# A change to a kernel

A Trainium2 kernel in raw Bass. Each change is traced through the code before it is run; then its result is given, and at the end why.

## The inputs

From the reference program:

~~~python
kernel_name = 'mk_seq_preln_d1_jaxref_r4_9ed6d1'
_drawn_inputs = setup_inputs
def setup_inputs(seed: int=0):
    np.random.seed(seed)
    _w = jnp.asarray
    def _L0_attn_setup():
        import jax, jax.numpy as jnp
        import numpy as np
        DIM = 256
        HEADS = 16
        DIM_HEAD = 64
        DIM_INNER = HEADS * DIM_HEAD
        def rms_norm(x, gamma):
            eps = 1e-12
            norm = jnp.maximum(jnp.linalg.norm(x, axis=-1, keepdims=True), eps)
            return x / norm * x.shape[-1] ** 0.5 * (gamma + 1.0)
        key = jax.random.key(seed)
        k1, k2, k3 = jax.random.split(key, 3)
        x = jax.random.normal(k1, (2, 512, DIM), dtype=jnp.float32)
        gamma = jnp.zeros((DIM,), dtype=jnp.float32)
        w_qkv = jax.random.normal(k2, (DIM, DIM_INNER * 3), dtype=jnp.float32) * DIM ** (-0.5)
        w_out = jax.random.normal(k3, (DIM_INNER, DIM), dtype=jnp.float32) * DIM_INNER ** (-0.5)
        return {'x': x, 'gamma': gamma, 'w_qkv': w_qkv, 'w_out': w_out}
    _L0_attn_in = _L0_attn_setup()
    def _L0_ffn_setup():
        import jax, jax.numpy as jnp
        import numpy as np
        NUM_EXPERTS = 8
        TOP_K = 2
        key = jax.random.key(seed)
        ks = jax.random.split(key, 4)
        B, S, H, F = (4, 1024, 256, 1024)
        x = jax.random.normal(ks[0], (B, S, H), dtype=jnp.float32)
        router_w = jax.random.normal(ks[1], (H, NUM_EXPERTS), dtype=jnp.float32) * 0.02
        w1 = jax.random.normal(ks[2], (H, F), dtype=jnp.float32) * 0.02
        b1 = jnp.zeros((F,), dtype=jnp.float32)
        w2 = jax.random.normal(ks[3], (F, H), dtype=jnp.float32) * 0.02
        b2 = jnp.zeros((H,), dtype=jnp.float32)
        return {'x': x, 'router_w': router_w, 'w1': w1, 'b1': b1, 'w2': w2, 'b2': b2}
    _L0_ffn_in = _L0_ffn_setup()
    _d = {'L0_attn_x': _L0_attn_in['x'], 'L0_attn_gamma': _L0_attn_in['gamma'], 'L0_attn_w_qkv': _L0_attn_in['w_qkv'], 'L0_attn_w_out': _L0_attn_in['w_out'], 'L0_ffn_router_w': _L0_ffn_in['router_w'], 'L0_ffn_w1': _L0_ffn_in['w1'], 'L0_ffn_b1': _L0_ffn_in['b1'], 'L0_ffn_w2': _L0_ffn_in['w2'], 'L0_ffn_b2': _L0_ffn_in['b2']}
    _x0 = _d['L0_attn_x']
    _d['L0_attn_x'] = jax.random.normal(jax.random.fold_in(jax.random.key(seed), 1), (8, 512, 256), dtype=_x0.dtype)
    del _x0
    return _d
def setup_inputs(seed=0):
    import zlib
    import numpy as np
    out = dict(_drawn_inputs(seed))
    spreads = {'L0_attn_gamma': (0.0, 0.416), 'L0_ffn_b1': (0.0, 0.1), 'L0_ffn_b2': (0.0, 0.1)}
    factors = {'L0_ffn_router_w': 8.0}
    for name, (base, spread) in spreads.items():
        noise = np.random.default_rng([zlib.crc32(name.encode()), seed]).standard_normal(out[name].shape)
        drawn = base * np.exp(spread * noise) if base else spread * noise
        out[name] = jnp.asarray(drawn.astype(out[name].dtype))
    for name, factor in factors.items():
        out[name] = (out[name] * factor).astype(out[name].dtype)
    return out
~~~

## The kernel

This version passes the check below. Parts that the changes do not touch are left out, as marked.

~~~python
from contextlib import ExitStack
import concourse.bass as bass
from concourse import mybir
F32 = mybir.dt.float32
F32R = mybir.dt.float32r
ALU = mybir.AluOpType
ACT = mybir.ActivationFunctionType
AX = mybir.AxisListType
P = 128
B, SEQ, D = 8, 512, 256
HEADS, DH = 16, 64
INNER = HEADS * DH
FF = 1024
EXPERTS = 8
TT = SEQ // P
KT = D // P
FT = FF // P
PAIRS = HEADS // 2
NPAIR = B * PAIRS
# ... lines 20 to 28 left out
LAST_LN_SLOT = NUNIT
SPLIT_STEP = 13
FIRST_STEP = -10
LAST_STEP = NUNIT // 2 + 1
STEPS = NUNIT // 2
SPB_STEPS = SPB // 2
FIRST_SLOT = LN_SLOT - SPB
LAST_SLOT = NUNIT + 3
# ... lines 37 to 46 stand in the diff
PS_DOWN = (5, 6, 4, 7)
PS_LAST_OUT = (3, 1)
def odd_banks(step):
    return PS_PT[0] if (step + 1) // 2 % 2 else PS_PT[1]
def even_banks(step):
    return PS_PT[0] + PS_PT[1] - odd_banks(step)
def tile_banks(n):
    return odd_banks((n + 3) // 2) if n % 2 else even_banks((n + 2) // 2)
def value_bank(pair, h):
    step = 2 * pair + 3
    return even_banks(step) if h else odd_banks(step) + 1
def plan_aux():
    plan, index, bank_of = {}, {}, []
    for step in range(FIRST_STEP, LAST_STEP + 1):
        blocks = []
        if step == -4:
            blocks += [(7, "xt", 0), (8, "xt", 1)]
# ... lines 64 to 79 left out
        for place, *task in sorted(blocks):
            index[tuple(task)] = len(index)
            by_place = {1: odd_banks(step), 2: PS_SCORE[0], 3: odd_banks(step) + 1}
            bank_of.append(PS_FIRST[tuple(task)] if tuple(task) in PS_FIRST else by_place[place])
            plan.setdefault(step, []).append((index[tuple(task)], place, *task))
    last_out = []
    for part in range(2):
        task = ("out", NPAIR // 2 - 1, part)
        index[task] = len(index)
        bank_of.append(PS_LAST_OUT[part])
        last_out.append((index[task], 0, *task))
    return plan, index, bank_of, last_out
# ... lines 92 to 98 stand in the diff
    x1_dram = nc.dram_tensor("x1_scratch", (B, P, TT, D), F32, kind="Internal").ap()
    wqkv_v = w_qkv.rearrange("(k p) n -> p k n", p=P)
    wout_v = w_out.rearrange("(k p) n -> p k n", p=P)
    w1_v = w1.rearrange("(k p) n -> p k n", p=P)
    w2_v = w2.rearrange("(k p) n -> p k n", p=P)
    rw_v = router_w.rearrange("(k p) e -> p k e", p=P)
    with ExitStack() as ctx:
        def sb(name, shape, dt, scope=ctx):
            return scope.enter_context(nc.sbuf_tensor(name, shape, dt))
        def sem(name):
            return ctx.enter_context(nc.semaphore(name))
        ps = ctx.enter_context(nc.psum_tensor("ps", [P, 8, 512], F32))
        wbig_parts = sb("wbig", [P, 2, KT * 3 * INNER], F32R)
        wbig = [wbig_parts[:, 0, :], wbig_parts[:, 1, :]]
        wqkv = [w[:, :].rearrange("p (k n) -> p k n", k=KT) for w in wbig]
        w1s = [w[:, 0:KT * FF].rearrange("p (k n) -> p k n", k=KT) for w in wbig]
        w2_both = wbig_parts[:, :, KT * FF:KT * FF + FT * D].rearrange("p i (k n) -> p k i n", k=FT)
        w2s = [w[:, KT * FF:KT * FF + FT * D].rearrange("p (k n) -> p k n", k=FT) for w in wbig]
        identity = sb("identity", [P, P], F32)
        gain = sb("gain", [P, KT], F32)
        gamma_sb = sb("gamma_sb", [P, KT], F32)
        b1_sb = sb("b1_sb", [P, FT], F32)
        rw_sb = sb("rw_sb", [P, KT, EXPERTS], F32)
        rw_parts = sb("rw_parts", [P, KT, 2 * EXPERTS], F32R)
# ... lines 123 to 130 left out
        xn = sb("xn", [P, TT, D], F32)
        xblocks = sb("xblocks", [P, TT, D], F32)
        xT = [sb("xT_hi", [P, KT, SEQ], F32R), sb("xT_lo", [P, KT, SEQ], F32R)]
        QL, QH, KH, KL = range(4)
        nat = sb("nat", [P, 2, 4, SEQ], F32R)
# ... lines 136 to 142 left out
        halves_out = sb("halves_out", [P, 2, SEQ], F32, att)
        att_hi_v = sb("att_hi_v", [P, SEQ], F32, att)
        att_lo_v = sb("att_lo_v", [P, SEQ], F32, att)
        NATT = 3
        attT = [sb("attT_hi", [P, NATT, SEQ], F32R, att), sb("attT_lo", [P, NATT, SEQ], F32R, att)]
# ... lines 148 to 152 left out
        xn_by_block = xn[:, :, :].rearrange("p t d -> p (t d)").rearrange(
            "p (c k t j) -> p c k t j", c=P // QUAD, k=KT, t=TT)
        xn_turned = xn[:, :, :].rearrange("p t d -> p (t d)").rearrange("p (g k q) -> p k g q", g=P // QUAD, k=KT)
        f_xT = [(xT[0], nat[:, 0, 0:2]), (xT[1], nat[:, 0, 2:4])]
        f_h = [prob[:, 1, 0:SEQ], prob[:, 1, SEQ:2 * SEQ], prob[:, 0, 0:SEQ]]
# ... lines 158 to 164 left out
        r_blocks = sb("r_blocks", [QUAD, SEQ // QUAD, QUAD], F32, ffn)
# ... lines 166 to 176 left out
        r_pair = sb("r_pair", [P, TT, 2], F32, ffn)
        r_weight = sb("r_weight", [P, 2, TT], F32, ffn)
        ffn.close()
        s_const = sem("const_loaded")
        s_router = sem("router_weights_loaded")
        s_b2 = sem("b2_loaded")
        s_x_first = [sem(f"first_x_loaded{i}") for i in range(TT)]
        s_x = sem("x_loaded")
# ... lines 185 to 193 stand in the diff
        s_wload = [sem(f"weights_loaded{i}") for i in range(3)]
        s_warm = sem("warm_operand_set")
        s_whi = sem("weights_hi")
        s_wlo = sem("weights_lo")
        s_wlo_pool = sem("weights_lo_pool")
        s_half = sem("exponents_set")
        s_dve = sem("dve_step")
        s_var = sem("variance_ready")
        s_pow = sem("powers_ready")
        s_xn_first = sem("first_xn_tile_ready")
# ... lines 204 to 224 left out
        s_auxhi = sem("aux_hi_done")
        s_aux = sem("aux_block_done")
# ... lines 227 to 248 left out
        def aux_bank(block_no):
            return bank_of[block_no]
        def done_no(*task):
            return other_tasks.index(task) + 1
# ... lines 253 to 258 left out
        N_CONST = 2
        N_CHUNKS = 12
        wqkv_parts = [w[:, :].rearrange("p (k c n) -> p k c n", k=KT, c=3) for w in wbig]
# ... lines 262 to 265 left out
        def weight_chunk(i):
# ... lines 267 to 269 left out
            if i < 8:
                c = slice((i - 6) * 4, (i - 6) * 4 + 4)
# ... lines 272 to 274 left out
            c = slice((i - 10) * 4, (i - 10) * 4 + 4)
# ... lines 276 to 278 left out
        loads_of = [KT] * 6 + [1] * (N_CHUNKS - 6)
# ... lines 280 to 284 left out
        first_stage = [v[:, :].rearrange("p (k c n) -> p k c n", k=KT, c=2) for v in (att_hi_v, att_lo_v)]
        first_stage.append(xres[:, 0:2, :])
# ... lines 287 to 289 left out
        first_parts = [[first_columns(g, w[:, :].rearrange("p (k c n) -> p k c n", k=KT, c=3)) for w in wbig]
                       for g in range(3)]
        def weight_stage(i):
            whole = (wstage[:, :], xn[:, :, :].rearrange("p t d -> p (t d)"),
# ... lines 294 to 296 left out
            if i % 2 == 0:
                return whole.rearrange("p (k c n) -> p k c n", k=KT, c=2)
            return whole[:, 0:KT * 2 * P].rearrange("p (k n) -> p k n", k=KT)
# ... lines 300 to 306 left out
        def load_weight(sp, i):
            if nth_in_stage[i]:
                wait_weight_split(sp, max(j for j in range(i) if stage_of[j] == stage_of[i]))
            elif stage_of[i] == 1:
                sp.wait_ge(s_auxfull, aux_index[("xt", KT - 1)] + 1)
# ... lines 312 to 314 left out
            for k in range(KT):
                sp.dma_start(weight_stage(i)[:, k], weight_chunk(i)[0][:, k]).then_inc(s_wload[stage_of[i]], 16)
        def weight_slots(slot):
            return slot_of_chunks.get(slot, [])
        def ln_task(slot):
            if slot < FIRST_SLOT + SPB // 2:
                return (0, slot - FIRST_SLOT) if 0 <= slot - FIRST_SLOT < 9 else None
            b, rel = divmod(slot, SPB)
# ... lines 323 to 334 left out
        def halves_of(pair):
            first = 2 * pair % NHALF
            return (slice(0, 3, 2), True) if first == 2 else (slice(first, first + 2), False)
        def pair_tokens(pair, tile):
            tile = (tile + 2) % TT if halves_of(pair)[1] else tile
            return slice(tile * P, (tile + 1) * P)
        def turned_blocks(step):
            return [block for block in aux_of(step)[1] if block[2] == "xt"]
        def late_blocks(step):
            return [block for block in aux_at.get(step, [])
                    if block[1:3] == (3, "k") or block[1] > 3 and block[2] != "xt"]
# ... lines 346 to 353 left out
        def bank_blocks(bank):
            return ps[:, bank, :].rearrange("p (a q) -> p a q", a=2 * TT)
        def two_bank_blocks(bank):
            return ps[:, bank:bank + 2, :].rearrange("p r (a q) -> p a r q", a=2 * TT)
        @block.sync
        def _(sp):
            for t in range(TT):
                sp.dma_start(xin[:, t, :], x_v[0][:, t, :]).then_inc(s_x_first[t], 16)
            sp.dma_start(identity[:, :], ident).then_inc(s_const, 16)
            sp.dma_start(gamma_sb[:, :], gamma_cols).then_inc(s_const, 16)
            for g in range(3):
                for k in range(KT):
                    sp.dma_start(first_stage[g][:, k], first_source[g][:, k]).then_inc(s_first_load[g], 16)
# ... lines 367 to 369 left out
            for k in range(KT):
# ... lines 371 to 387 left out
            def spread_input(m):
                sp.wait_ge(s_stored, 16 * m)
                by_column = blocks_dram[m - 1].rearrange("(g j) c n -> c j g n", g=P // QUAD)
                for c in range(P // QUAD):
                    sp.dma_start(xn[c * QUAD:(c + 1) * QUAD], by_column[c]).then_inc(s_spread, 16)
            def load_x1(c):
                sp.dma_start(f_x1[c % 2], x1_dram[c]).then_inc(s_fx1[c % 2], 16)
            for slot in range(FIRST_SLOT, LAST_SLOT + 1):
                b, rel = divmod(slot, SPB)
                if slot == UP_SLOT + 1:
                    sp.wait_ge(s_pt, 2 * NUNIT - 2)
                    load_x1(0)
                if rel == 24:
                    if b + 1 == 0:
                        sp.wait_ge(s_xn_first, TT)
# ... lines 403 to 407 left out
                pair = (slot - 7) // 4
                if slot == LAST_SLOT:
# ... lines 410 to 412 left out
                if rel % 4 == 3 and 0 <= pair < NPAIR:
                    regroup(pair)
                if rel == 23 and 0 <= b < B:
                    spread_input(b + 1)
                if rel == 13 and 1 <= b < B:
                    sp.wait_ge(s_added, added_no(4 * b - 1, 1))
                    sp.dma_start(x1_dram[b - 1], xres[:, :, :]).then_inc(s_x1, 16)
                if rel == 14 and 0 <= b < B:
# ... lines 421 to 427 stand in the diff
                for i in weight_slots(slot - 1):
                    if 3 < i + 1 < N_CHUNKS:
                        load_weight(sp, i + 1)
            def spread_logits(c):
                sp.wait_ge(s_flt, c + 1)
                if c >= 1:
                    sp.wait_ge(s_frs, c)
                blocks = r_blocks[:, :, 0:2 * EXPERTS].rearrange("p (t g) e -> p g t e", t=TT)
                for g in range(P // QUAD):
                    sp.dma_start(r_parts[g * QUAD:(g + 1) * QUAD], blocks[:, g]).then_inc(s_frt, 16)
            def store_out(c, part):
                pieces = 2 if c == B - 1 and part == 1 else 1
                for i in range(pieces):
                    sp.wait_ge(s_fo, 2 * c + part + 1 + i)
                    tiles = slice(2 * part + i, 2 * part + i + 2 // pieces)
# ... lines 443 to 469 left out
        @block.tensor
        def _(pe):
            def products(dst, stationary, moving, first, last):
                terms = [(0, 0), (1, 0), (0, 1)]
                for n, (i, j) in enumerate(terms):
                    ins = pe.matmul(dst, stationary[i], moving[j], start=first and n == 0,
                                    stop=last and n == len(terms) - 1)
                return ins
# ... lines 478 to 484 stand in the diff
                if n == 1:
                    pe.wait_ge(s_aux, done_no("q", 0))
                if n >= 2:
                    pe.wait_ge(s_exp, 2 * (n - 2) + 2)
                if n % 2 == 0:
                    for block in aux_of(n // 2 - 1)[0]:
                        if block[1:3] == (2, "out"):
                            pe.wait_ge(s_added, added_no(*block[3:]))
                q0 = tile * P
                part = nat[:, pair % 2]
                for q_part, k_part in ((QH, KH), (QL, KH)):
                    if n == 0 and q_part == QL:
                        pe.wait_ge(s_q_first, 1)
                    for h in range(2):
                        rows = slice(h * DH, (h + 1) * DH)
                        pe.matmul(ps[:, PS_SCORE[n % 2] + h, :], part[rows, q_part, q0:q0 + P], part[rows, k_part, :],
                                  start=q_part == QH, stop=False)
                if n == 0:
                    pe.wait_ge(s_aux, done_no("k", 0))
                for h in range(2):
                    rows = slice(h * DH, (h + 1) * DH)
                    pe.matmul(ps[:, PS_SCORE[n % 2] + h, :], part[rows, QH, q0:q0 + P], part[rows, KL, :],
                              start=False, stop=True).then_inc(s_score, 1)
            def transpose_prob(n):
                bank = tile_banks(n)
# ... lines 510 to 512 left out
                if step % 2:
                    if n % 2 and n >= 3:
                        pe.wait_ge(s_ptlo, 2 * (n - 1) + 2)
                    elif n >= 2:
                        if projected:
                            pe.wait_ge(s_aux, done_no(*projected[-1]))
# ... lines 519 to 522 left out
                else:
                    if n == 1:
                        pe.wait_ge(s_aux, done_no("v", 0, 1))
                    elif n % 2 and projected:
                        pe.wait_ge(s_aux, done_no(*projected[-1]))
# ... lines 528 to 531 left out
                for a in range(2 * TT):
                    if a % TT == 0:
                        pe.wait_ge(s_prob, 2 * n + a // TT + 1)
                    for r in range(2):
                        rows = slice(r * DH, (r + 1) * DH)
                        ins = pe.transpose(ps[:, bank + r, a * DH:(a + 1) * DH],
                                           prob[rows, n % NPROB, a * P:(a + 1) * P], identity[rows, rows])
                        if a == 2 * TT - 1:
                            ins.then_inc(s_pt, 1)
            def weighted_values(pair):
                quad = pair // 2
                pe.wait_ge(s_aux, done_no("v", quad, 1))
                for h in range(2):
                    pe.wait_ge(s_ptlo, 2 * min(TT * pair + TT + h, NUNIT))
                    if pair == NPAIR - 1:
                        pe.wait_ge(s_added, added_no(NPAIR // 2 - 2, 1))
                    for part in range(2):
                        for k in range(TT):
                            ins = pe.matmul(ps[:, value_bank(pair, h), :], vbuf[:, quad % 2, k, pair % 2 * 2 + h, :],
                                            pT[part][:, halves_of(pair)[0], h * TT + k, :],
# ... lines 552 to 569 stand in the diff
                base = INNER + pair % PAIRS * P
                if pair in (2, 4, 6):
                    wait_weight_split(pe, pair - 2)
                products(ps[:, aux_bank(block_no), :], [w[:, 0, base:base + P] for w in wqkv],
                         [v[:, 0, :] for v in xT], True, False)
                pe.matmul(ps[:, aux_bank(block_no), :], wqkv[0][:, 1, base:base + P], xT[0][:, 1, :],
                          start=False, stop=False)
# ... lines 577 to 583 stand in the diff
                    pe.wait_ge(s_exp, 2 * (2 * step) + 1)
# ... lines 585 to 614 stand in the diff
                            ins = pe.matmul(bank, wqkv[0][:, 1, base:base + P], xT[1][:, 1, :], start=False, stop=True)
                        else:
                            for k in range(KT):
                                ins = products(bank, [w[:, k, base:base + P] for w in wqkv],
                                               [v[:, k, :] for v in xT], k == 0, k == KT - 1)
                elif kind == "v":
# ... lines 621 to 627 stand in the diff
                        c = (2 * part + t) * P
                        for k in range(KT):
                            ins = products(bank[:, t * D:(t + 1) * D], [v[:, k, c:c + P] for v in xT],
                                           [w[:, k, base:base + 4 * DH] for w in wqkv], k == 0, k == KT - 1)
                elif kind == "out":
                    quarter, part = args
                    wait_weight_split(pe, 6 if quarter < 2 else 7)
                    if part == 0:
                        pe.wait_ge(s_att, 2 * quarter + 2)
                    for i in range(2):
                        for pair in (2 * quarter, 2 * quarter + 1):
                            ins = products(bank[:, i * D:(i + 1) * D],
# ... lines 640 to 642 left out
            def last_outs():
                pe.wait_ge(s_gelu, FT)
                pe.wait_ge(s_att, NPAIR)
                for block_no, _, _, _, part in last_out:
                    for i in range(2):
                        for pair in (NPAIR - 2, NPAIR - 1):
                            ins = products(ps[:, aux_bank(block_no), i * D:(i + 1) * D],
# ... lines 650 to 657 left out
            def route(c):
# ... lines 659 to 663 left out
                for k in range(KT):
                    for part in range(2):
                        ins = pe.matmul(ps[0:2 * EXPERTS, PS_ROUTER, :], rw_parts[:, k, :],
                                        f_xT[part][c % 2][:, k, :], start=k == 0 and part == 0,
                                        stop=k == KT - 1 and part == 1)
                ins.then_inc(s_frm, 1)
            def up(c, f):
# ... lines 671 to 679 left out
                for k in range(KT):
                    ins = products(ps[:, PS_UP[n % 2], :], [w[:, k, f * P:(f + 1) * P] for w in w1s],
                                   [v[c % 2][:, k, :] for v in f_xT], k == 0, k == KT - 1)
                ins.then_inc(s_up, 1)
            def down(c, tile):
# ... lines 685 to 687 left out
                bank = ps[:, down_bank(c, tile), :]
                tokens = [[hidden(i, f)[:, tile * P:(tile + 1) * P] for f in range(FT)] for i in range(2)]
                if by_parts(c, tile):
                    for f in range(FT - 1):
                        if tile == 0:
                            pe.wait_ge(s_hhi, c * FT + f + 1)
                        pe.matmul(bank, tokens[0][f], w2_both[:, f], start=f == 0, stop=False)
                    for f in range(FT):
                        if tile == 0:
                            pe.wait_ge(s_hlo, c * FT + f + 1)
                        pe.matmul(bank[:, 0:D], tokens[1][f], w2s[0][:, f, :], start=False, stop=False)
                    ins = pe.matmul(bank, tokens[0][FT - 1], w2_both[:, FT - 1], start=False, stop=True)
                else:
                    for f in range(FT):
                        ins = products(bank[:, 0:D], [v[f] for v in tokens], [w[:, f, :] for w in w2s],
# ... lines 703 to 705 left out
            def keep_warm(count):
                for n in range(count):
                    pe.matmul(ps[:, PS_SCORE[1], :], pT[0][:, 0, 0, 0:P], pT[0][:, 0, 0:2, :], start=True, stop=True)
            SCORE_TILES = {1: (4,), 2: (5,), STEPS - 1: (NUNIT - 1,)}
            pe.wait_ge(s_warm, 1)
            for step in range(FIRST_STEP, LAST_STEP + 1):
                keep_warm(WARM.get(step, 0))
# ... lines 713 to 759 left out
        @block.scalar
        def _(act):
            def aux_hi(block_no, place, kind, *args):
                if kind == "out":
                    return
                if (kind, *args) == ("q", 0):
                    act.wait_ge(s_q_first_full, 1)
                else:
# ... lines 768 to 776 stand in the diff
                        act.wait_ge(s_score, 2 * TT * (pair - 1))
                    start = P if pair == 0 else 0
                    if start:
                        act.activation(nat[:, 0, QH, 0:start], ps[:, PS_Q_FIRST, 0:start], ACT.Copy, scale=SCALE)\
                            .then_inc(s_q_first_hi, 1)
                        act.wait_ge(s_auxfull, block_no + 1)
                    ins = act.activation(nat[:, pair % 2, QH, start:], bank[:, start:], ACT.Copy, scale=SCALE)
                elif kind == "k":
                    pair, = args
                    ins = act.activation(nat[:, pair % 2, KH, :], bank, ACT.Copy)
                elif kind == "v":
                    quad, part = args
                    if part == 0 and quad >= 2:
                        act.wait_ge(s_pv, 4 * (quad - 1))
                    for t in range(2):
                        ins = act.activation(v_slots(quad, 2 * part + t)[:, :, 0::3, :],
                                             bank[:, t * D:(t + 1) * D].rearrange("p (g h d) -> p g h d", g=2, h=2),
                                             ACT.Copy)
                ins.then_inc(s_auxhi, 1)
            def x2_hi(c):
                act.wait_ge(s_spread, N_SPREAD * (B + c))
                act.activation(by_group(f_xT[0][c % 2]), xn_turned, ACT.Copy).then_inc(s_fxthi, 1)
            def transposed_hi(n):
                t = n // 2
                act.wait_ge(s_pt, 2 * n + 2)
                if n % 2 == 0:
                    if t >= NHALF:
                        act.wait_ge(s_pv, 2 * ((t - NHALF) // 2) + 2)
                    act.activation(even_tile(n)[0], two_bank_blocks(tile_banks(n)), ACT.Copy).then_inc(s_pthi, 2)
                    return
                for r in range(2):
                    act.activation(odd_tiles(n)[r][0], bank_blocks(tile_banks(n) + r), ACT.Copy).then_inc(s_pthi, 1)
            def exp(n):
# ... lines 810 to 812 left out
                for j in range(2):
                    act.activation(prob[:, n % NPROB, j * SEQ:(j + 1) * SEQ],
                                   ps[:, PS_SCORE[n % 2] + j, :], ACT.Exp,
                                   bias=negmax[:, n % 4, j:j + 1], accum_out=rowsum[:, n % 4, j:j + 1])\
                        .then_inc(s_exp, 1)
            def copy_halves(pair, h):
# ... lines 819 to 821 left out
                act.activation(halves_out[:, h, :], ps[:, value_bank(pair, h), :], ACT.Copy).then_inc(s_halves, 1)
            def gelu(n):
# ... lines 824 to 826 left out
                act.activation(f_h[n % 3], ps[:, PS_UP[n % 2], :], ACT.Gelu_apprx_tanh,
                               bias=b1_sb[:, n % FT:n % FT + 1]).then_inc(s_gelu, 1)
            def split_weights(slot):
                for g in {FIRST_SLOT + 2: (0,), -7: (1, 2)}.get(slot, ()):
                    act.wait_ge(s_first_load[g], 16 * KT)
                    act.activation(first_parts[g][0], first_stage[g], ACT.Copy).then_inc(s_first_hi, 1)
                for i in weight_slots(slot):
                    if i not in POOL_HI:
                        split_weight(i)
            def split_weight(i):
                wait_weight_loaded(act, i)
                act.activation(weight_chunk(i)[1][0], weight_stage(i), ACT.Copy).then_inc(s_whi, 1)
            for step in range(FIRST_STEP, LAST_STEP + 1):
# ... lines 840 to 882 left out
                if c == 0:
                    router_exp(0)
                if c + 1 < B:
                    router_exp(c + 1)
        @block.gpsimd
        def _(pool):
            pool.memset(halves[:, :], -0.5).then_inc(s_half, 1)
            pool.wait_ge(s_half, 1)
# ... lines 891 to 896 stand in the diff
                c, f = divmod(n, FT)
                pool.wait_ge(s_gelu, n + 1)
                if c == 0 and f in (0, TT):
                    pool.wait_ge(s_pv, 2 * NPAIR - 2 if f == 0 else 2 * NPAIR)
                if c >= 1 and f == 0:
                    pool.wait_ge(s_down, 2 * c)
                pool.tensor_scalar(hidden(0, f), f_h[n % 3], 1.0, 1.0, ALU.mult, ALU.mult)\
                    .then_inc(s_hhi, 1)
            def split_weight(i):
                hi_part, lo_part = weight_chunk(i)[1]
                if i in POOL_HI:
                    wait_weight_loaded(pool, i)
                    if i >= 8:
                        pool.wait_ge(s_auxfull, aux_index[("qk"[i - 8], NPAIR - 1)] + 1)
                    times(hi_part, weight_stage(i), 1.0).then_inc(s_whi, 1)
                pool.wait_ge(s_whi, i + 1)
                pool.tensor_tensor(lo_part, weight_stage(i), hi_part, ALU.subtract).then_inc(s_wlo_pool, 1)
            def normalise_prob(n):
                pool.wait_ge(s_inv, n + 1)
                for j in range(2):
                    p = prob[:, n % NPROB, j * SEQ:(j + 1) * SEQ]
                    times(p, p, rowinv[:, n % 4, j:j + 1]).then_inc(s_prob, 1)
            def attention_out(pair):
                pool.wait_ge(s_merge, 64 * (pair + 1))
                pool.tensor_tensor(att_hi_v[:, :], att_hi_v[:, :], att_lo_v[:, :], ALU.add).then_inc(s_head, 1)
                pool.wait_ge(s_head, pair + 1)
                if pair >= NATT:
                    pool.wait_ge(s_auxfull, aux_index[("out", (pair - NATT) // 2, 1)] + 1)
                times(attT[0][:, pair % NATT, :], att_hi_v[:, :], 1.0).then_inc(s_atthi, 1)
                pool.wait_ge(s_atthi, pair + 1)
                pool.tensor_tensor(attT[1][:, pair % NATT, :], att_hi_v[:, :], attT[0][:, pair % NATT, :],
                                   ALU.subtract).then_inc(s_att, 1)
            def input_hi(m):
                pool.wait_ge(s_spread, N_SPREAD * m)
                pool.wait_ge(s_auxfull, aux_index[("v", 4 * m - 1, 1)] + 1)
                for k in range(KT):
                    times(by_group(xT[0])[:, k], xn_turned[:, k], gain[:, k:k + 1] if m < B else 1.0).then_inc(s_xhi, 1)
# ... lines 934 to 943 stand in the diff
                if 2 * step - 1 == LAST_LN_SLOT + 1:
# ... lines 945 to 951 stand in the diff
                    split_weight(8)
                if step == STEPS - 2:
                    split_weight(9)
                if split_step(step):
                    input_hi(split_step(step))
                if 0 <= 2 * step < NUNIT:
                    normalise_prob(2 * step)
                if pair_at(step - 1) is not None:
                    attention_out(pair_at(step - 1))
                for slot in (2 * step, 2 * step + 1):
                    for i in weight_slots(slot):
                        if i in POOL_CHUNKS and i < 8:
                            split_weight(i)
                    if slot in HIDDEN_SLOTS:
                        hidden_hi(HIDDEN_SLOTS.index(slot))
# ... lines 967 to 975 left out
        def _(dve):
# ... lines 977 to 982 left out
            def statistics_step(src, t, first, last, variance, op):
                ins = dve.bn_stats(ln_stats[:, t, :], src)
                if t == last:
# ... lines 986 to 989 left out
                    tiles = slice(first, last + 1)
# ... lines 991 to 993 left out
            def normalise_by_block(t):
                return normalise(xn_by_block[:, :, :, t, :],
                                 xin[:, t, :].rearrange("p (k c j) -> p c k j", k=KT, c=P // QUAD), t)
            def normalise(dst, src, t):
                return dve.tensor_scalar(dst, src, ln_mv[:, t, 0:1], ln_scale[:, t:t + 1], ALU.subtract, ALU.mult)
            def lo(dst, full, hi, scale=None):
                if scale is None:
                    return dve.tensor_tensor(dst, full, hi, ALU.subtract)
                return dve.scalar_tensor_tensor(dst, full, scale, hi, ALU.mult, ALU.subtract)
            def aux_done(block_no, place, kind, *args):
                bank = ps[:, aux_bank(block_no), :]
                if kind == "out":
                    quarter, part = args
                    dve.wait_ge(s_auxfull, block_no + 1)
                    if quarter % 4 == 0:
                        dve.wait_ge(s_xres, 16 * (quarter // 4 + 1))
                    else:
                        dve.wait_ge(s_added, added_no(quarter - 1, part))
                    tiles = slice(2 * part, 2 * part + 2)
# ... lines 1013 to 1026 stand in the diff
                    ins = lo(part[:, QL, start:], bank[:, start:], part[:, QH, start:], SCALE)
                elif kind == "k":
                    part = nat[:, args[0] % 2]
                    ins = lo(part[:, KL, :], bank, part[:, KH, :])
                else:
                    quad, part = args
                    for t in range(2):
                        slots = v_slots(quad, 2 * part + t)
                        ins = lo(slots[:, :, 1:3, :],
                                 bank[:, t * D:(t + 1) * D].rearrange("p (g h d) -> p g h d", g=2, h=2),
                                 slots[:, :, 0::3, :])
                ins.then_inc(s_aux, 1)
            def wait_input(m):
                dve.wait_ge(s_x, 16 * (P // QUAD) * m)
            def turn_input(half):
                places = slice(2 * half, 2 * half + 2)
                dve.transpose(xblocks[:, places, :].rearrange("p c n -> p (c n)"),
                              xn[:, places, :].rearrange("p c n -> p (c n)")).then_inc(s_blocks, 1)
            def input_lo(m):
                for k in range(KT):
                    dve.wait_ge(s_xhi, KT * (m - 1) + k + 1)
                    ins = lo(by_group(xT[1])[:, k], xn_turned[:, k], by_group(xT[0])[:, k], gain[:, k:k + 1] if m < B else None)
                ins.then_inc(s_xlo, 1)
            def ffn_stats(c, t):
                if t == 0:
                    wait_input(B + c)
                statistics_step(xin[:, t, :], t, 0, TT - 1, LN_EPS, ALU.add)
# ... lines 1054 to 1059 left out
            def ffn_split(c):
                dve.wait_ge(s_fxthi, c)
                lo(by_group(f_xT[1][c % 2]), xn_turned, by_group(f_xT[0][c % 2])).then_inc(s_fxtlo, 1)
            def transposed_lo(n):
                if n % 2 == 0:
                    hi_part, lo_part = even_tile(n)
                    dve.wait_ge(s_pthi, 2 * n + 2)
                    lo(lo_part, two_bank_blocks(tile_banks(n)), hi_part).then_inc(s_ptlo, 2)
                    return
                for r in range(2):
                    hi_part, lo_part = odd_tiles(n)[r]
                    dve.wait_ge(s_pthi, 2 * n + r + 1)
                    lo(lo_part, bank_blocks(tile_banks(n) + r), hi_part).then_inc(s_ptlo, 1)
            def row_max(n):
                dve.wait_ge(s_score, 2 * n + 2)
                dve.tensor_reduce(negmax[:, n % 4, :], ps[:, PS_SCORE[n % 2]:PS_SCORE[n % 2] + 2, :],
                                  AX.X, ALU.max, negate=True).then_inc(s_max, 1)
            def row_inverse(n):
                dve.wait_ge(s_exp, 2 * n + 2)
                dve.reciprocal(rowinv[:, n % 4, :], rowsum[:, n % 4, :]).then_inc(s_inv, 1)
            def hidden_lo(n):
                dve.wait_ge(s_hhi, n + 1)
                lo(hidden(1, n % FT), f_h[n % 3], hidden(0, n % FT)).then_inc(s_hlo, 1)
            def weight_lo(i):
                dve.wait_ge(s_whi, i + 1)
# ... lines 1085 to 1093 stand in the diff
                if slot == LAST_LN_SLOT + 2:
                    ffn_normalise(1)
                if slot == LAST_LN_SLOT + 3:
                    turn_input(0)
                    turn_input(1)
                if slot in HIDDEN_SLOTS:
                    hidden_lo(HIDDEN_SLOTS.index(slot))
                task = ln_task(slot)
                if task:
                    b, step = task
# ... lines 1104 to 1114 left out
                    elif step == 10 and b == B:
                        dve.wait_ge(s_router, 16 * (KT + 1))
                        link(dve.tensor_copy(rw_parts[:, :, 0:EXPERTS], rw_sb[:, :, :]))
                        link(lo(rw_parts[:, :, EXPERTS:], rw_sb[:, :, :], rw_parts[:, :, 0:EXPERTS]))
                    elif step in (9, 13) and b >= 1:
                        dve.wait_ge(s_xn, b)
                        turn_input((step - 9) // 4)
                    elif step in (6, 8):
                        dve.wait_ge(s_pow, (step - 6) // 2 + 1 if b == 0 else b + 2)
                        if step == 6 and b == 1:
                            wait_weight_split(dve, 3)
                        for t in (step - 6, step - 5):
                            ins = normalise_by_block(t) if b else normalise(xn[:, t, :], xb[:, t, :], t)
                            if b == 0:
# ... lines 1129 to 1137 stand in the diff
                if step == 1:
                    row_max(2)
                    aux_done(*late_blocks(0)[0])
                    row_max(3)
                    row_inverse(2)
                    for block_of_aux in late_blocks(0)[1:]:
                        aux_done(*block_of_aux)
                    transposed_lo(0)
# ... lines 1146 to 1174 left out
            def turn_logits(c):
# ... lines 1176 to 1178 left out
                dve.transpose(r_blocks[:, :, :].rearrange("p j e -> p (j e)"), ps[0:QUAD, PS_ROUTER, :])\
                    .then_inc(s_flt, 1)
            def routing_shift(c):
                dve.wait_ge(s_frt, 16 * (P // QUAD) * (c + 1))
                link(dve.tensor_tensor(r_logit[:, :, :], r_parts[:, :, 0:EXPERTS], r_parts[:, :, EXPERTS:], ALU.add))
                link(dve.tensor_reduce(r_max[:, :], r_logit[:, :, :], AX.X, ALU.max))
                dve.tensor_tensor(r_shift[:, :, :], r_logit[:, :, :],
                                  r_max[:, :].unsqueeze(2).broadcast_to((P, TT, EXPERTS)),
                                  ALU.subtract).then_inc(s_frs, 1)
            def routing_weight(c):
# ... lines 1189 to 1191 left out
                link(dve.tensor_tensor(r_prob[:, :, :], r_exp[:, :, :],
                                       r_inv[:, :].unsqueeze(2).broadcast_to((P, TT, EXPERTS)), ALU.mult))
# ... lines 1194 to 1196 left out
                link(dve.tensor_tensor(r_tsum[:, :], r_top[:, :, 0], r_top[:, :, 1], ALU.add))
                link(dve.reciprocal(r_tinv[:, :], r_tsum[:, :]))
                link(dve.tensor_tensor(r_pair[:, :, :], r_top[:, :, 0:2],
                                       r_tinv[:, :].unsqueeze(2).broadcast_to((P, TT, 2)), ALU.mult))
                link(dve.tensor_tensor(r_weight[:, c % 2, :], r_pair[:, :, 0], r_pair[:, :, 1], ALU.add))
            def base(c):
# ... lines 1203 to 1207 left out
                for tile in range(TT):
                    ins = dve.scalar_tensor_tensor(f_o[:, c % 2, tile, :], b2_sb[:, :],
                                                   r_weight[:, c % 2, tile:tile + 1],
                                                   f_x1[c % 2][:, tile, :], ALU.mult, ALU.add)
                ins.then_inc(s_base, 1)
            def finish(c, part):
                dve.wait_ge(s_base, c + 1)
                dve.wait_ge(s_down, 2 * c + part + 1)
                for tile in (2 * part, 2 * part + 1):
                    if not by_parts(c, tile):
                        dve.wait_ge(s_down, 2 * c + 3)
                    for half in range(2 if by_parts(c, tile) else 1):
                        ins = dve.scalar_tensor_tensor(f_o[:, c % 2, tile, :],
                                                       ps[:, down_bank(c, tile), half * D:(half + 1) * D],
                                                       r_weight[:, c % 2, tile:tile + 1],
                                                       f_o[:, c % 2, tile, :], ALU.mult, ALU.add)
                        if half == 0 and by_parts(c, tile):
# ... lines 1225 to 1227 left out
            for c in range(B):
# ... lines 1229 to 1239 left out
                if c >= 1:
                    base(c)
                if c == 0:
# ... lines 1243 to 1245 left out
                    base(0)
# ... lines 1247 to 1267 left out
def kernel(**inputs):
# ... lines 1269 to 1272 left out
    arrays = {
        "x": get("L0_attn_x"),
        "gamma_cols": np.ascontiguousarray(get("L0_attn_gamma").reshape(KT, P).T),
# ... lines 1276 to 1286 left out
    args = [nc.dram_tensor(k, v.shape, mybir.dt.from_np(v.dtype), kind="ExternalInput").ap()
            for k, v in arrays.items()]
    out = nc.dram_tensor("out_y", (B, SEQ, D), F32, kind="ExternalOutput").ap()
    layer_kernel(nc, *args, out)
    result = run_bass_kernel_spmd(nc, [arrays], core_ids=[0])
    return result.results[0]["out_y"]
~~~

## The check

Each version is built for the chip and then run in the instruction-level simulator with its race detector on. The run must end, and the outputs must be finite and agree with the reference within bounds. A version can fail by a data race, a semaphore race, a deadlock, NaN or inf, wrong values, a read of memory that it has not written, or a refusal by the build. The simulator fills memory that was never written with NaN and refuses most reads of bytes that still belong to an earlier tile. The race detector takes semaphore waits and drains, with what follows from them, as order. Queue order serves between TensorE's matmuls and transposes, except in the row-tile case below; on another engine it does not order a compute instruction's write after an earlier compute instruction's read, whatever the distance. It also counts as data races, when nothing orders them, two engines on one PSUM bank and 32-partition quadrant, reads included; two matmuls from different row tiles of one tiling mode into one bank and quadrant; and two Pool instructions in which different Q7 cores both read or both write the same 16 partitions, the cores being counted from each operand's start partition. A wait on an engine's compute instruction covers its earlier compute instructions. Most reads of SBUF or PSUM bytes last written under another tensor's name are refused, padding included.

## Change 1, to the kernel above

~~~diff
--- before.py
+++ after.py
@@ -37,10 +37,11 @@
 UP_SLOT = NUNIT
 TAIL_UPS = 4
 QUAD = 32
-WARM = {FIRST_STEP: 12, -3: 1}
+WARM = {FIRST_STEP: 12}
 PS_SCORE = (0, 2)
 PS_PT = (4, 6)
-PS_FIRST = {("xt", 0): 6, ("xt", 1): 7, ("k", 0): 4, ("q", 0): 6, ("q", 1): 4, ("k", 1): 5, ("v", 0, 0): 4, ("v", 0, 1): 5}
+PS_XT = ((0, 1), (7, 3))
+PS_FIRST = {("xt", 0): 0, ("xt", 1): 7, ("k", 0): 4, ("q", 0): 6, ("q", 1): 4, ("k", 1): 5, ("v", 0, 0): 4, ("v", 0, 1): 5}
 PS_Q_FIRST = 5
 PS_UP = (0, 1)
 PS_ROUTER = 2
@@ -92,7 +93,7 @@
 def layer_kernel(nc, x, gamma_cols, w_qkv, w_out, router_w, w1, b1_cols, w2, b2_rows, ident, out):
     aux_at, aux_index, bank_of, last_out = plan_aux()
     out_tasks = [task for task in aux_index if task[0] == "out"]
-    other_tasks = [task for task in aux_index if task[0] != "out"]
+    other_tasks = [task for task in aux_index if task[0] not in ("out", "xt")]
     x_v = x.rearrange("b (p t) d -> b p t d", t=TT)
     out_v = out.rearrange("b (p t) d -> b p t d", t=TT)
     blocks_dram = nc.dram_tensor("blocks_scratch", (2 * B - 1, P, TT, D), F32, kind="Internal").ap()
@@ -185,9 +186,10 @@
         s_xres = sem("residual_loaded")
         s_first_load = [sem(f"first_columns_loaded{g}") for g in range(3)]
         s_first_hi = sem("first_columns_hi")
-        s_first_lo = sem("first_columns_lo")
         s_first_lo_pool = sem("first_columns_lo_pool")
         s_gain = sem("gain_ready")
+        s_xt_hi = sem("first_xT_hi_half_ready")
+        s_xt_lo = sem("first_xT_lo_half_ready")
         s_q_first_full = sem("first_query_tile_in_psum")
         s_q_first_hi = sem("first_query_tile_hi")
         s_q_first = sem("first_query_tile_done")
@@ -421,7 +423,7 @@
                     if b >= 1:
                         sp.wait_ge(s_x1, 16 * b)
                     else:
-                        sp.wait_ge(s_first_lo_pool, 2)
+                        sp.wait_ge(s_first_lo_pool, 3)
                     sp.dma_start(xres[:, :, :], x_v[b]).then_inc(s_xres, 16)
                 if rel == 20 and 0 <= b < B:
                     store_blocks(b + 1)
@@ -478,7 +480,7 @@
             def scores(n):
                 pair, tile = divmod(n, TT)
                 if n == 0:
-                    pe.wait_ge(s_auxhi, aux_index[("k", 0)] + 1)
+                    pe.wait_ge(s_auxhi, done_no("k", 0))
                     pe.wait_ge(s_q_first_hi, 1)
                 elif tile == 0:
                     pe.wait_ge(s_aux, done_no("k", pair))
@@ -552,18 +554,16 @@
                                             start=part == 0 and k == 0, stop=part == 1 and k == TT - 1)
                     ins.then_inc(s_pv, 1)
             def first_product(dst, base, queries):
-                for i, j in ((0, 0), (1, 0), (0, 1)):
+                halves_in = 1 if queries.stop <= SEQ // 2 else 2
+                for i, j in ((0, 0), (0, 1), (1, 0)):
                     if (i, j) == (0, 0):
                         pe.wait_ge(s_first_hi, 1)
                     if i == 1:
-                        pe.wait_ge(s_first_lo, 1)
+                        pe.wait_ge(s_first_lo_pool, 1)
                     for k in range(KT):
-                        if j == 0:
-                            pe.wait_ge(s_auxhi, aux_index[("xt", k)] + 1)
-                        else:
-                            pe.wait_ge(s_aux, done_no("xt", k))
+                        pe.wait_ge(s_xt_lo if j else s_xt_hi, KT * (halves_in - 1) + k + 1)
                         ins = pe.matmul(dst, wqkv[i][:, k, base:base + P], xT[j][:, k, queries],
-                                        start=i + j == 0 and k == 0, stop=j == 1 and k == KT - 1)
+                                        start=i + j == 0 and k == 0, stop=i == 1 and k == KT - 1)
                 return ins
             def begin_keys(step, block_no, place, kind, pair):
                 pe.wait_ge(s_ptlo, 2 * (2 * step - 3) + 2)
@@ -577,7 +577,8 @@
             def aux(step, block_no, place, kind, *args):
                 tile = 2 * step - 3
                 begun = kind == "k" and any(block[2] == "out" for block in aux_of(step)[0])
-                same_bank = [j for j in range(block_no) if aux_bank(j) == aux_bank(block_no)]
+                same_bank = [task for task in other_tasks
+                             if aux_index[task] < block_no and aux_bank(aux_index[task]) == aux_bank(block_no)]
                 if begun:
                     pass
                 elif place == 2:
@@ -585,30 +586,32 @@
                 elif place in (1, 3) and 0 <= tile < NUNIT:
                     pe.wait_ge(s_ptlo, 2 * tile + (1 if place == 1 else 2))
                 elif same_bank:
-                    pe.wait_ge(s_aux, same_bank[-1] + 1)
+                    pe.wait_ge(s_aux, done_no(*same_bank[-1]))
                 if kind == "q" and args[0] % PAIRS == 0 and args[0]:
                     pe.wait_ge(s_xlo, args[0] // PAIRS)
                 bank = ps[:, aux_bank(block_no), :]
                 if kind == "xt":
-                    k, = args
+                    half, = args
                     pe.wait_ge(s_const, 16 * N_CONST)
-                    for t in range(TT):
-                        if k == 0:
-                            pe.wait_ge(s_xn_first, t + 1)
-                        ins = pe.transpose(bank[:, t * P:(t + 1) * P], xn[:, t, k * P:(k + 1) * P],
-                                           identity[:, :])
+                    for t in (2 * half, 2 * half + 1):
+                        pe.wait_ge(s_xn_first, t + 1)
+                        for k in range(KT):
+                            ins = pe.transpose(ps[:, PS_XT[half][k], t * P:(t + 1) * P], xn[:, t, k * P:(k + 1) * P],
+                                               identity[:, :])
                 elif kind in "qk":
                     pair, = args
                     base = (kind == "k") * INNER + pair % PAIRS * P
                     if pair == 1:
-                        pe.wait_ge(s_first_lo_pool, 1)
+                        pe.wait_ge(s_first_lo_pool, 2)
                     elif pair in (2, 4, 6):
                         wait_weight_split(pe, pair - 2)
                     if pair == 0 and kind == "q":
                         first_product(ps[:, PS_Q_FIRST, 0:P], base, slice(0, P)).then_inc(s_q_first_full, 1)
                         ins = first_product(bank[:, P:], base, slice(P, SEQ))
                     elif pair == 0:
-                        ins = first_product(bank, base, slice(0, SEQ))
+                        for half in range(2):
+                            tokens = slice(half * SEQ // 2, (half + 1) * SEQ // 2)
+                            ins = first_product(bank[:, tokens], base, tokens)
                     else:
                         if begun:
                             pe.matmul(bank, wqkv[1][:, 1, base:base + P], xT[0][:, 1, :], start=False, stop=False)
@@ -621,7 +624,7 @@
                     quad, part = args
                     base = 2 * INNER + quad % (PAIRS // 2) * 4 * DH
                     if quad == 0:
-                        pe.wait_ge(s_first_lo_pool, 2)
+                        pe.wait_ge(s_first_lo_pool, 3)
                     elif quad < PAIRS // 2:
                         wait_weight_split(pe, 2 * quad - 1)
                     for t in range(2):
@@ -768,9 +771,12 @@
                     act.wait_ge(s_auxfull, block_no + 1)
                 bank = ps[:, aux_bank(block_no), :]
                 if kind == "xt":
-                    k, = args
+                    tokens = slice(args[0] * SEQ // 2, (args[0] + 1) * SEQ // 2)
                     act.wait_ge(s_gain, 1)
-                    ins = act.activation(xT[0][:, k, :], bank, ACT.Copy, scale=gain[:, k:k + 1])
+                    for k in range(KT):
+                        act.activation(xT[0][:, k, tokens], ps[:, PS_XT[args[0]][k], tokens], ACT.Copy, scale=gain[:, k:k + 1])\
+                            .then_inc(s_xt_hi, 1)
+                    return
                 elif kind == "q":
                     pair, = args
                     if pair >= 2:
@@ -891,6 +897,10 @@
             def powers(n, tiles=slice(0, TT)):
                 pool.wait_ge(s_var, n + 1)
                 pool.tensor_tensor(ln_scale[:, tiles], ln_var[:, tiles], halves[:, tiles], ALU.pow).then_inc(s_pow, 1)
+            def first_lo(g):
+                pool.wait_ge(s_first_hi, g + 1)
+                pool.tensor_tensor(first_parts[g][1], first_stage[g], first_parts[g][0], ALU.subtract)\
+                    .then_inc(s_first_lo_pool, 1)
             def times(dst, src, scalar):
                 return pool.tensor_scalar(dst, src, scalar, 1.0, ALU.mult, ALU.mult)
             def hidden_hi(n):
@@ -934,10 +944,8 @@
             for step in range(FIRST_STEP, LAST_STEP + 1):
                 if step == -4:
                     pool.wait_ge(s_xn_first, TT)
-                    for g in (1, 2):
-                        pool.wait_ge(s_first_hi, g + 1)
-                        pool.tensor_tensor(first_parts[g][1], first_stage[g], first_parts[g][0], ALU.subtract)\
-                            .then_inc(s_first_lo_pool, 1)
+                    first_lo(1)
+                    first_lo(2)
                 if 0 <= 2 * step - 1 < NUNIT:
                     normalise_prob(2 * step - 1)
                 task = ln_task(2 * step - 1)
@@ -945,7 +953,10 @@
                     powers(B + 2)
                 elif task == (0, 4):
                     powers(0, slice(0, 2))
+                    pool.wait_ge(s_const, 16 * N_CONST)
+                    pool.tensor_scalar(gain[:, :], gamma_sb[:, :], 1.0, 1.0, ALU.add, ALU.mult).then_inc(s_gain, 1)
                     powers(1, slice(2, TT))
+                    first_lo(0)
                 elif task and task[0] and task[1] == 3:
                     powers(task[0] + 1)
                 if step == STEPS - 4:
@@ -1013,14 +1024,20 @@
                     dve.tensor_tensor(xres[:, tiles, :], bank.rearrange("p (t d) -> p t d", t=2), xres[:, tiles, :],
                                       ALU.add).then_inc(s_added, 1)
                     return
-                hi_no = done_no(kind, *args)
                 if (kind, *args) == ("q", 0):
                     dve.wait_ge(s_q_first_hi, 1)
                     lo(nat[:, 0, QL, 0:P], ps[:, PS_Q_FIRST, 0:P], nat[:, 0, QH, 0:P], SCALE).then_inc(s_q_first, 1)
-                dve.wait_ge(s_auxhi, hi_no)
                 if kind == "xt":
-                    k, = args
-                    ins = lo(xT[1][:, k, :], bank, xT[0][:, k, :], gain[:, k:k + 1])
+                    dve.wait_ge(s_gain, 1)
+                else:
+                    dve.wait_ge(s_auxhi, done_no(kind, *args))
+                if kind == "xt":
+                    tokens = slice(args[0] * SEQ // 2, (args[0] + 1) * SEQ // 2)
+                    for k in range(KT):
+                        dve.wait_ge(s_xt_hi, KT * args[0] + k + 1)
+                        lo(xT[1][:, k, tokens], ps[:, PS_XT[args[0]][k], tokens], xT[0][:, k, tokens], gain[:, k:k + 1])\
+                            .then_inc(s_xt_lo, 1)
+                    return
                 elif kind == "q":
                     part = nat[:, args[0] % 2]
                     start = P if args[0] == 0 else 0
@@ -1085,9 +1102,6 @@
                 hi_part, lo_part = weight_chunk(i)[1]
                 lo(lo_part, weight_stage(i), hi_part).then_inc(s_wlo, 1)
             def slot_tasks(slot):
-                if slot == -10:
-                    dve.wait_ge(s_first_hi, 1)
-                    lo(first_parts[0][1], first_stage[0], first_parts[0][0]).then_inc(s_first_lo, 1)
                 if slot == LAST_LN_SLOT:
                     for t in range(TT):
                         ffn_stats(1, t)
@@ -1129,9 +1143,6 @@
                                 ins.then_inc(s_xn_first, 1)
                         if step == 8 and b >= 1:
                             ins.then_inc(s_xn, 1)
-                        if step == 8 and b == 0:
-                            dve.wait_ge(s_const, 16 * N_CONST)
-                            dve.tensor_scalar(gain[:, :], gamma_sb[:, :], 1.0, None, ALU.add).then_inc(s_gain, 1)
             for step in range(FIRST_STEP, LAST_STEP + 2):
                 if 0 <= 2 * step - 1 < NUNIT and step < STEPS - 1:
                     row_inverse(2 * step - 1)
~~~

### Trace

1. Hunks in order.
   - `WARM` loses `-3: 1`. `PS_XT = ((0, 1), (7, 3))` is new, and `PS_FIRST[("xt", 0)]` moves from bank 6 to bank 0.
   - `other_tasks` drops "xt", so `done_no` shifts, and with it the counts on `s_aux` and `s_auxhi`.
   - `s_first_lo` goes; `s_xt_hi` and `s_xt_lo` come.
   - The `xres` load now waits `s_first_lo_pool` 3.
   - `scores(0)` waits `done_no("k", 0)` on `s_auxhi`.
   - `first_product` reorders its terms and waits by token half.
   - `same_bank` becomes a list of tasks.
   - "xt" transposes, copies and lo parts go by half of the tokens instead of by `k`; key 0 is built in two halves.
   - Waits for pair 1 and quad 0 become `s_first_lo_pool` 2 and 3.
   - Pool gains `first_lo(0)` and the `gain` write; DVE loses both.

2. Counter renumbering. The "xt" branches of `aux_hi` and `aux_done` both `return` before `ins.then_inc(s_auxhi, 1)` and `ins.then_inc(s_aux, 1)`. "out" also returns early in both. The remaining increments therefore match `other_tasks` one for one, in the same order. `scores(0)` uses `done_no("k", 0)`, the right number. `s_auxfull` is still indexed by `block_no`, as in `act.wait_ge(s_auxfull, block_no + 1)` and the `aux_index[("xt", KT - 1)] + 1` in `load_weight`. The PE "xt" branch still sets `ins`; the increment on it is in a part left out, which is outside the diff. Every printed wait on either counter uses `done_no`.

3. `same_bank`. This branch runs only when no unit tile is at `2 * step - 3`, or for a place outside 1 to 3. The last step is 129, with tile 255, still below 256, so at places 1 and 3 only early steps reach it. Bank 4: q 1 follows k 0 and waits `done_no("k", 0)`; v 0 0 follows q 1. Bank 5: v 0 1 follows k 1. Bank 6: q 0 now has no predecessor, and no "xt" data lies there any more. The tasks are unchanged in order, so `same_bank[-1]` is the latest.

4. Half semaphores. ACT increments `s_xt_hi` in the order half 0 k 0, half 0 k 1, half 1 k 0, half 1 k 1: values 1 to 4. DVE does the same with `s_xt_lo`. `first_product` waits `KT * (halves_in - 1) + k + 1`. For `slice(0, 128)` and `slice(0, 256)`, `halves_in` is 1 and the waits are 1 and 2. For `slice(256, 512)` and `slice(128, 512)` they are 3 and 4. `slice(128, 512)` also reads half 0, which 3 covers because the increments come in order from one engine. Could two increments meet one wait? Each semaphore has one producer queue, so no.

5. Are the new banks free of conflict? PE writes banks 0 and 1, then 7 and 3, each at its own token columns. ACT reads bank 0, then 1. DVE reads bank 0 only after `s_xt_hi` 1, when ACT is on bank 1, and bank 1 after 2. In half 1 DVE takes bank 7 after 3, and bank 3 after 4. Meanwhile PE writes banks 7 and 3 during half 0's copies, then banks 4, 5 and 6. ACT and DVE wait for the whole half: ACT by `s_auxfull`, DVE through `s_xt_hi`. No two engines share a bank unordered.

6. Does `scores(0)` overwrite banks 0 and 1, or `scores(1)` banks 2 and 3, before DVE has read them? Building key 0 makes PE wait `s_xt_lo` 4 in its second half, before the scores on the same queue. That covers ACT's reads too, since DVE waited `s_xt_hi` 4. Bank 7 is next written by the transposes of probability tile 0 (`even_banks(1)` is 6), later on PE. The warm-up matmuls use bank 2 only and come first on PE. These hazards are closed by `pe.wait_ge(s_xt_lo if j else s_xt_hi, ...)`.

7. Accumulation in bank 4. Half 0 runs six matmuls, starting at (0,0) k 0 and stopping at (1,0) k 1; the stop condition `i == 1 and k == KT - 1` fits the new term order. Half 1's start clears the written bits of the whole bank, but the Trainium skill's PSUM page states that bits are cleared, not data, and half 0's group is complete. ACT reads the bank only after the block is full, so no PE write meets a read. Query 0 uses separate banks 5 and 6.

8. Moved `gain`. Pool waits `s_const` 32 (two loads), then writes `gain` as (gamma + 1) * 1. ACT and DVE both wait `s_gain` 1 before using it. Pool's own later read in `input_hi` comes after `s_auxfull` for a v block, which PE reached through `s_xt_hi`, which ACT reached through `s_gain`. That chain is a real semaphore order; moreover each core keeps to its own partitions here. DVE's later `input_lo` follows its own `s_gain` wait. The operands are [128, 2] in SBUF, legal for Pool.

9. Moved `first_lo(0)`. It waits `s_first_hi` 1, given by ACT at `FIRST_SLOT + 2` after a load. Pool reaches it at ln step 4; the later calls at step -4 give `s_first_lo_pool` 2 and 3. PE waits 1 for the wlo columns of group 0, 2 for pair 1, 3 for quad 0; `xres`, which is `first_stage[2]`, waits 3. All agree. `first_stage[0]` is `att_hi_v`, which the merge overwrites only after attention of pair 0, behind PE's wait for 1. The deleted DVE wait served just the deleted subtraction. Hidden lines naming `s_first_lo` cannot be checked.

10. Can the longer Pool sequence lock? Pool gives `s_pow` 1, waits for constants, then gives `s_pow` 2 once `s_var` is 2, then waits on ACT's early split. DVE's steps 6 and 8 need `s_pow` 1 and 2, and neither follows `first_lo(0)`. ACT's split needs only a DMA. Pool's next printed wait, `s_xn_first` 4, needs DVE step 8, already fed. PE's half 0 needs two `xn` tiles, half 1 four. DVE's "xt" work needs ACT, which needs PE and `s_gain`. There is no cycle in the printed order.

11. Data coverage. Half h fills tokens `h*256` to `h*256+255` of both `k` rows; transposes for t = 2h and 2h+1 land at `t * P`, exactly the columns read. `xT` is written in full before pair 1 uses it, since PE has waited 4 on both counters. Overwriting `xn` by weight stage 1 still waits for "xt" 1, the last reader. No column is read unwritten.

12. Weighing: no fault appears in the printed lines. The riskiest access is `scores(0)` and `scores(1)` reusing banks 0, 1 and 3, closed by the `s_xt_lo` 4 wait in key 0's second half. The residual risk is a left-out line still using an old count or `s_first_lo`. The forecast is a pass.

Verdict before the run: it passes the check (chance of passing: 87 in 100).

### Result

The version passed the check.

## Why change 1 passed

A near version failed with a data race:

~~~text
PsumBankConflict: PSUM bank conflict (core 0): Activation READ(ps) and the earlier PE WRITE(ps) both use PSUM bank 6, partitions 0-31, and nothing orders them: the earlier instruction is PE instruction #19 and engine Activation is only synchronized with PE instructions through #16.
Prior Instruction I-880 :  PE Matmult wait:S[first_xn_tile_ready]>=4 out=[dt.float32@ps_set+3456:[[4096, 128], [1, 128]]] in=[dt.float32@identity_set:[[128, 128], [1, 128]], dt.float32@xn_set+768:[[1024, 128], [1, 128]]] start_tensor_calc=True stop_tensor_calc=True is_transpose=True tile_size=(128, 128) tile_position=(0, 0) 
[cut]
~~~

From that version to this one:

~~~diff
--- before.py
+++ after.py
@@ -41,6 +41,6 @@
 PS_SCORE = (0, 2)
 PS_PT = (4, 6)
-PS_XT = (6, 7)
-PS_FIRST = {("xt", 0): 6, ("xt", 1): 7, ("k", 0): 4, ("q", 0): 6, ("q", 1): 4, ("k", 1): 5, ("v", 0, 0): 4, ("v", 0, 1): 5}
+PS_XT = ((0, 1), (7, 3))
+PS_FIRST = {("xt", 0): 0, ("xt", 1): 7, ("k", 0): 4, ("q", 0): 6, ("q", 1): 4, ("k", 1): 5, ("v", 0, 0): 4, ("v", 0, 1): 5}
 PS_Q_FIRST = 5
 PS_UP = (0, 1)
@@ -597,5 +597,5 @@
                         pe.wait_ge(s_xn_first, t + 1)
                         for k in range(KT):
-                            ins = pe.transpose(ps[:, PS_XT[k], t * P:(t + 1) * P], xn[:, t, k * P:(k + 1) * P],
+                            ins = pe.transpose(ps[:, PS_XT[half][k], t * P:(t + 1) * P], xn[:, t, k * P:(k + 1) * P],
                                                identity[:, :])
                 elif kind in "qk":
@@ -775,5 +775,5 @@
                     act.wait_ge(s_gain, 1)
                     for k in range(KT):
-                        act.activation(xT[0][:, k, tokens], ps[:, PS_XT[k], tokens], ACT.Copy, scale=gain[:, k:k + 1])\
+                        act.activation(xT[0][:, k, tokens], ps[:, PS_XT[args[0]][k], tokens], ACT.Copy, scale=gain[:, k:k + 1])\
                             .then_inc(s_xt_hi, 1)
                     return
@@ -1036,5 +1036,5 @@
                     for k in range(KT):
                         dve.wait_ge(s_xt_hi, KT * args[0] + k + 1)
-                        lo(xT[1][:, k, tokens], ps[:, PS_XT[k], tokens], xT[0][:, k, tokens], gain[:, k:k + 1])\
+                        lo(xT[1][:, k, tokens], ps[:, PS_XT[args[0]][k], tokens], xT[0][:, k, tokens], gain[:, k:k + 1])\
                             .then_inc(s_xt_lo, 1)
                     return
~~~

Splitting the first transposes by token half makes PE write half 1 while ACT and DVE may still read half 0. Nothing makes PE wait for those reads: the "xt" branch waits only on `s_const` and `s_xn_first`, and `same_bank` lists `other_tasks`, which no longer holds "xt". So the halves must lie in different banks. `PS_XT = ((0, 1), (7, 3))`, indexed as `PS_XT[half][k]`, does that.

The near version had `PS_XT = (6, 7)`, so both halves of one `k` shared a bank. Its message names a transpose with `out` at `ps_set+3456`, which is 6 * 512 + 384: bank 6, tokens 384 to 511. The input `xn_set+768` is 3 * 256, so t = 3, k = 0. Counting 12 warm matmuls and four half-0 transposes gives 16, and #19 is the third transpose of half 1. ACT was synchronized through #16, the end of half 0, which makes its read likely the half-0, k = 0 copy.

The deciding rule, two engines on one bank and quadrant unordered, is stated by the check, the message and the Trainium skill's PSUM page. In the passing version ACT and DVE take each bank in turn through `s_xt_hi`, and later score writes to banks 0, 1 and 3 follow PE's wait for `s_xt_lo` 4.

On a chip. No chip run of this version is shown, and a pass in the simulator leaves that open.

The trace in hindsight. The forecast was right. Step 5 decided it: it places PE on banks 7 and 3 "during half 0's copies" and sees that the readers are elsewhere, the hazard of the near version; step 6 adds the later reuse of banks 0, 1 and 3. Step 3's task order and its last step of 129 rest on left-out lines, as do step 6's "next written" for bank 7, step 9's merge order and step 10's ACT order. The pass settles, in the simulator, the doubt over a hidden line still using an old count or `s_first_lo`.

To carry over. When a PSUM evacuation is split into parts so that PE can fill the next part during the copy, check that the parts lie in different banks or 32-partition quadrants, or that PE waits for the readers; disjoint columns of one bank and quadrant do not separate them.
